# Pool-side waiting in the spike loop of the spiking feed-forward block, with a small Pool scratch operation

A Trainium2 kernel in raw Bass, reviewed for correctness before it was run.

## The reference

~~~python
import numpy as np
import jax
import jax.numpy as jnp
def _softmax(x, axis=-1):
    return jax.nn.softmax(x, axis=axis)
def _gelu(x):
    return jax.nn.gelu(x, approximate=True)
def _silu(x):
    return jax.nn.silu(x)
def _sigmoid(x):
    return jax.nn.sigmoid(x)
def _layernorm(x, axis=-1, eps=1e-05):
    m = jnp.mean(x, axis=axis, keepdims=True)
    v = jnp.var(x, axis=axis, keepdims=True)
    return (x - m) / jnp.sqrt(v + eps)
def _scatter_add(tgt, idx, src, axis=0):
    return tgt.at[idx].add(src)
def _segment_sum(src, seg, n):
    return jax.ops.segment_sum(src, seg, n)
kernel_name = 'mk_flamingo_gated_d2_seqx_r8_2a051a'
def setup_inputs(seed: int=0):
    np.random.seed(seed)
    _w = jnp.asarray
    def _rec_inputs():
        import jax
        import jax.numpy as jnp
        _rk = jax.random.key(seed)
        x = -0.0002928 + 1 * jax.random.normal(jax.random.fold_in(_rk, 1), (64, 128, 128), jnp.float32)
        _lenS = 128 - jax.random.randint(jax.random.fold_in(_rk, 7), (64,), 0, max(1, 128 // 4) + 1, jnp.int32)
        _lenS2 = 77 - jax.random.randint(jax.random.fold_in(_rk, 8), (64,), 0, max(1, 77 // 4) + 1, jnp.int32)
        _ctx_1024P = jax.random.normal(jax.random.fold_in(_rk, 11), (64, 16, 128), jnp.float32)
        _ctx_1024c = jax.random.dirichlet(jax.random.fold_in(_rk, 511), 0.3 * jnp.ones((16,), jnp.float32), (64, 77))
        _ctx_1024t = jnp.einsum('bsk,bkd->bsd', _ctx_1024c, _ctx_1024P)
        _ctx_1024t = _ctx_1024t * jax.lax.rsqrt(jnp.mean(jnp.square(_ctx_1024t)) + 1e-12) * 0.953939
        ctx_1024 = -1.39393e-06 + 0.999914 * (_ctx_1024t + 0.3 * jax.random.normal(jax.random.fold_in(_rk, 611), (64, 77, 128), jnp.float32))
        _validS = jnp.arange(128)[None, :] < _lenS[:, None]
        _validS2 = jnp.arange(77)[None, :] < _lenS2[:, None]
        _causal = jnp.tril(jnp.ones((128, 128), dtype=bool))
        mask_BxS2_bf1 = jnp.ones((64, 77), dtype=bool)
        _g = jax.random.normal(jax.random.fold_in(_rk, 9001), (2, 2), jnp.float32)
        _g = jnp.sign(_g) * jnp.maximum(jnp.abs(_g), 1.0) + (_g == 0) * 1.0
        g_xattn = _g[0]
        g_ffn = _g[1]
        return (x, ctx_1024, mask_BxS2_bf1, g_xattn, g_ffn)
    x, ctx_1024, mask_BxS2_bf1, g_xattn, g_ffn = _rec_inputs()
    def _L0_xattn_setup():
        import jax, jax.numpy as jnp
        import numpy as np
        HEADS = 16
        DIM_HEAD = 64
        QUERY_DIM = 128
        CTX_DIM = 128
        INNER = HEADS * DIM_HEAD
        key = jax.random.key(seed)
        ks = jax.random.split(key, 7)
        B, N, M = (2, 256, 256)
        s = 0.02
        return {'x': jax.random.normal(ks[0], (B, N, QUERY_DIM), dtype=jnp.float32), 'context': jax.random.normal(ks[1], (B, M, CTX_DIM), dtype=jnp.float32), 'Wq': jax.random.normal(ks[2], (QUERY_DIM, INNER), dtype=jnp.float32) * s, 'Wk': jax.random.normal(ks[3], (CTX_DIM, INNER), dtype=jnp.float32) * s, 'Wv': jax.random.normal(ks[4], (CTX_DIM, INNER), dtype=jnp.float32) * s, 'Wo': jax.random.normal(ks[5], (INNER, QUERY_DIM), dtype=jnp.float32) * s, 'bo': jnp.zeros((QUERY_DIM,), dtype=jnp.float32)}
    _L0_xattn_all = _L0_xattn_setup()
    _L0_xattn_in = {k: v for k, v in _L0_xattn_all.items() if k in ('Wq', 'Wk', 'Wv', 'Wo', 'bo')}
    del _L0_xattn_all
    def _L0_ffn_setup():
        import jax, jax.numpy as jnp
        import numpy as np
        def _ste(w, w_q):
            return w + jax.lax.stop_gradient(w_q - w)
        def quantize_w8_per(w, axis):
            amax = jnp.clip(jnp.max(jnp.abs(w), axis=axis, keepdims=True), 1e-08, None)
            scale = 127.0 / amax
            w_q = jnp.clip(jnp.round(w * scale), -128.0, 127.0) / scale
            return _ste(w, w_q)
        def quantize_a16(x):
            amax = jnp.clip(jnp.max(jnp.abs(x)), 1e-08, None)
            scale = 32767.0 / amax
            x_q = jnp.clip(jnp.round(x * scale), -32768.0, 32767.0) / scale
            return _ste(x, x_q)
        key = jax.random.key(seed)
        k1, k2, k3 = jax.random.split(key, 3)
        d_model, d_ff = (128, 512)
        x = jax.random.normal(k1, (4, 256, d_model), dtype=jnp.float32)
        W_in = jax.random.normal(k2, (d_model, d_ff), dtype=jnp.float32) / np.sqrt(d_model)
        b_in = jnp.zeros((d_ff,), dtype=jnp.float32)
        W_out = jax.random.normal(k3, (d_ff, d_model), dtype=jnp.float32) / np.sqrt(d_ff)
        b_out = jnp.zeros((d_model,), dtype=jnp.float32)
        return {'x': x, 'W_in': W_in, 'b_in': b_in, 'W_out': W_out, 'b_out': b_out}
    _L0_ffn_all = _L0_ffn_setup()
    _L0_ffn_in = {k: v for k, v in _L0_ffn_all.items() if k in ('W_in', 'b_in', 'W_out', 'b_out')}
    del _L0_ffn_all
    def _L1_xattn_setup():
        import jax, jax.numpy as jnp
        import numpy as np
        HEADS = 16
        DIM_HEAD = 64
        SCALE = DIM_HEAD ** (-0.5)
        key = jax.random.key(seed)
        ks = jax.random.split(key, 6)
        B, Nq, Nkv, D = (4, 256, 128, 128)
        inner = HEADS * DIM_HEAD
        return {'x': jax.random.normal(ks[0], (B, Nq, D), dtype=jnp.float32), 'context': jax.random.normal(ks[1], (B, Nkv, D), dtype=jnp.float32), 'mask': jnp.ones((B, Nkv), dtype=bool), 'Wq': jax.random.normal(ks[2], (inner, D), dtype=jnp.float32) * D ** (-0.5), 'Wkv': jax.random.normal(ks[3], (2 * inner, D), dtype=jnp.float32) * D ** (-0.5), 'Wout': jax.random.normal(ks[4], (D, inner), dtype=jnp.float32) * inner ** (-0.5), 'b_out': jnp.zeros((D,), dtype=jnp.float32)}
    _L1_xattn_all = _L1_xattn_setup()
    _L1_xattn_in = {k: v for k, v in _L1_xattn_all.items() if k in ('Wq', 'Wkv', 'Wout', 'b_out')}
    del _L1_xattn_all
    def _L1_ffn_setup():
        import jax, jax.numpy as jnp
        import numpy as np
        import math
        BETA = 0.9
        THRESHOLD = 1.0
        NUM_STEPS = 5
        ALPHA = 2.0
        @jax.custom_vjp
        def spike_fn(u):
            return (u > 0).astype(u.dtype)
        def _spike_fwd(u):
            return (spike_fn(u), u)
        def _spike_bwd(u, g):
            s = jnp.pi / 2.0 * ALPHA * u
            return (g * (ALPHA / 2.0) / (1.0 + s * s),)
        spike_fn.defvjp(_spike_fwd, _spike_bwd)
        key = jax.random.key(seed)
        k1, k2, k3 = jax.random.split(key, 3)
        n_embd = 128
        x = jax.random.normal(k1, (4, 256, n_embd), dtype=jnp.float32)
        W_fc = jax.random.normal(k2, (4 * n_embd, n_embd), dtype=jnp.float32) / math.sqrt(n_embd)
        W_proj = jax.random.normal(k3, (n_embd, 4 * n_embd), dtype=jnp.float32) / math.sqrt(4 * n_embd)
        return {'x': x, 'W_fc': W_fc, 'W_proj': W_proj}
    _L1_ffn_all = _L1_ffn_setup()
    _L1_ffn_in = {k: v for k, v in _L1_ffn_all.items() if k in ('W_fc', 'W_proj')}
    del _L1_ffn_all
    return {'x': x, 'ctx_1024': ctx_1024, 'mask_BxS2_bf1': mask_BxS2_bf1, 'g_xattn': g_xattn, 'g_ffn': g_ffn, 'L0_xattn_Wq': _L0_xattn_in['Wq'], 'L0_xattn_Wk': _L0_xattn_in['Wk'], 'L0_xattn_Wv': _L0_xattn_in['Wv'], 'L0_xattn_Wo': _L0_xattn_in['Wo'], 'L0_xattn_bo': _L0_xattn_in['bo'], 'L0_ffn_W_in': _L0_ffn_in['W_in'], 'L0_ffn_b_in': _L0_ffn_in['b_in'], 'L0_ffn_W_out': _L0_ffn_in['W_out'], 'L0_ffn_b_out': _L0_ffn_in['b_out'], 'L1_xattn_Wq': _L1_xattn_in['Wq'], 'L1_xattn_Wkv': _L1_xattn_in['Wkv'], 'L1_xattn_Wout': _L1_xattn_in['Wout'], 'L1_xattn_b_out': _L1_xattn_in['b_out'], 'L1_ffn_W_fc': _L1_ffn_in['W_fc'], 'L1_ffn_W_proj': _L1_ffn_in['W_proj']}
def reference(x, ctx_1024, mask_BxS2_bf1, g_xattn, g_ffn, L0_xattn_Wq, L0_xattn_Wk, L0_xattn_Wv, L0_xattn_Wo, L0_xattn_bo, L0_ffn_W_in, L0_ffn_b_in, L0_ffn_W_out, L0_ffn_b_out, L1_xattn_Wq, L1_xattn_Wkv, L1_xattn_Wout, L1_xattn_b_out, L1_ffn_W_fc, L1_ffn_W_proj):
    import jax
    import jax.numpy as jnp
    def _L0_xattn_ref(x, context, Wq, Wk, Wv, Wo, bo):
        import jax, jax.numpy as jnp
        import numpy as np
        HEADS = 16
        DIM_HEAD = 64
        QUERY_DIM = 128
        CTX_DIM = 128
        INNER = HEADS * DIM_HEAD
        B, N, _ = x.shape
        M = context.shape[1]
        scale = DIM_HEAD ** (-0.5)
        q = (x @ Wq).reshape(B, N, HEADS, DIM_HEAD).transpose(0, 2, 1, 3)
        k = (context @ Wk).reshape(B, M, HEADS, DIM_HEAD).transpose(0, 2, 1, 3)
        v = (context @ Wv).reshape(B, M, HEADS, DIM_HEAD).transpose(0, 2, 1, 3)
        sim = jnp.einsum('bhid,bhjd->bhij', q, k) * scale
        attn = jax.nn.softmax(sim, axis=-1)
        out = jnp.einsum('bhij,bhjd->bhid', attn, v)
        out = out.transpose(0, 2, 1, 3).reshape(B, N, INNER)
        return out @ Wo + bo
    def _L0_ffn_ref(x, W_in, b_in, W_out, b_out):
        import jax, jax.numpy as jnp
        import numpy as np
        def _ste(w, w_q):
            return w + jax.lax.stop_gradient(w_q - w)
        def quantize_w8_per(w, axis):
            amax = jnp.clip(jnp.max(jnp.abs(w), axis=axis, keepdims=True), 1e-08, None)
            scale = 127.0 / amax
            w_q = jnp.clip(jnp.round(w * scale), -128.0, 127.0) / scale
            return _ste(w, w_q)
        def quantize_a16(x):
            amax = jnp.clip(jnp.max(jnp.abs(x)), 1e-08, None)
            scale = 32767.0 / amax
            x_q = jnp.clip(jnp.round(x * scale), -32768.0, 32767.0) / scale
            return _ste(x, x_q)
        W_in_sim = quantize_w8_per(W_in, axis=0)
        W_out_sim = quantize_w8_per(W_out, axis=1)
        x_sim = quantize_a16(x)
        hidden = jax.nn.gelu(x_sim @ W_in_sim + b_in, approximate=False)
        hidden_sim = quantize_a16(hidden)
        out = hidden_sim @ W_out_sim + b_out
        return out
    def _L1_xattn_ref(x, context, mask, Wq, Wkv, Wout, b_out):
        import jax, jax.numpy as jnp
        import numpy as np
        HEADS = 16
        DIM_HEAD = 64
        SCALE = DIM_HEAD ** (-0.5)
        B, Nq, _ = x.shape
        Nkv = context.shape[1]
        q = x @ Wq.T
        kv = context @ Wkv.T
        k, v = jnp.split(kv, 2, axis=-1)
        q = q.reshape(B, Nq, HEADS, DIM_HEAD).transpose(0, 2, 1, 3)
        k = k.reshape(B, Nkv, HEADS, DIM_HEAD).transpose(0, 2, 1, 3)
        v = v.reshape(B, Nkv, HEADS, DIM_HEAD).transpose(0, 2, 1, 3)
        sim = jnp.einsum('bhid,bhjd->bhij', q, k) * SCALE
        max_neg = -jnp.finfo(sim.dtype).max
        sim = jnp.where(mask[:, None, None, :], sim, max_neg)
        attn = jax.nn.softmax(sim, axis=-1)
        out = jnp.einsum('bhij,bhjd->bhid', attn, v)
        out = out.transpose(0, 2, 1, 3).reshape(B, Nq, HEADS * DIM_HEAD)
        return out @ Wout.T + b_out
    def _L1_ffn_ref(x, W_fc, W_proj):
        import jax, jax.numpy as jnp
        import numpy as np
        import math
        BETA = 0.9
        THRESHOLD = 1.0
        NUM_STEPS = 5
        ALPHA = 2.0
        @jax.custom_vjp
        def spike_fn(u):
            return (u > 0).astype(u.dtype)
        def _spike_fwd(u):
            return (spike_fn(u), u)
        def _spike_bwd(u, g):
            s = jnp.pi / 2.0 * ALPHA * u
            return (g * (ALPHA / 2.0) / (1.0 + s * s),)
        spike_fn.defvjp(_spike_fwd, _spike_bwd)
        h = jnp.square(jax.nn.relu(jnp.einsum('bsd,fd->bsf', x, W_fc)))
        y = jnp.einsum('bsf,df->bsd', h, W_proj)
        def step(mem, _):
            reset = jax.lax.stop_gradient(spike_fn(mem - THRESHOLD))
            mem_new = BETA * mem + y - reset * THRESHOLD
            spk = spike_fn(mem_new - THRESHOLD)
            return (mem_new, spk)
        mem0 = jnp.zeros_like(y)
        _, spks = jax.lax.scan(step, mem0, None, length=NUM_STEPS)
        return jnp.sum(spks, axis=0) / NUM_STEPS
    x = x + jnp.tanh(g_xattn[0]) * _L0_xattn_ref(_layernorm(x, axis=-1), ctx_1024, L0_xattn_Wq, L0_xattn_Wk, L0_xattn_Wv, L0_xattn_Wo, L0_xattn_bo)
    x = x + jnp.tanh(g_ffn[0]) * _L0_ffn_ref(_layernorm(x, axis=-1), L0_ffn_W_in, L0_ffn_b_in, L0_ffn_W_out, L0_ffn_b_out)
    x = x + jnp.tanh(g_xattn[1]) * _L1_xattn_ref(_layernorm(x, axis=-1), ctx_1024, mask_BxS2_bf1, L1_xattn_Wq, L1_xattn_Wkv, L1_xattn_Wout, L1_xattn_b_out)
    x = x + jnp.tanh(g_ffn[1]) * _L1_ffn_ref(_layernorm(x, axis=-1), L1_ffn_W_fc, L1_ffn_W_proj)
    return x
_drawn_inputs = setup_inputs
def setup_inputs(seed=0):
    import zlib
    import numpy as np
    out = dict(_drawn_inputs(seed))
    spreads = {'g_ffn': (-1.0, 0.6),
     'L0_xattn_bo': (0.0, 0.1),
     'L0_ffn_b_in': (0.0, 0.1),
     'L0_ffn_b_out': (0.0, 0.1),
     'L1_xattn_b_out': (0.0, 0.1)}
    factors = {'L0_xattn_Wq': 8.0, 'L0_xattn_Wk': 8.0}
    for name, (base, spread) in spreads.items():
        noise = np.random.default_rng([zlib.crc32(name.encode()), seed]).standard_normal(out[name].shape)
        drawn = base * np.exp(spread * noise) if base else spread * noise
        out[name] = jnp.asarray(drawn.astype(out[name].dtype))
    for name, factor in factors.items():
        out[name] = (out[name] * factor).astype(out[name].dtype)
    return out
~~~

## The kernel before

This version passed the check below.

Parts that the change does not touch are left out, as marked.

~~~python
from contextlib import ExitStack
import concourse.bass as bass
import concourse.mybir as mybir
F32 = mybir.dt.float32
F32R = mybir.dt.float32r
BF16 = mybir.dt.bfloat16
U8 = mybir.dt.uint8
ALU = mybir.AluOpType
ACT = mybir.ActivationFunctionType
X_AXIS = mybir.AxisListType.X
BATCH, QUERIES, KEYS, CH = 64, 128, 77, 128
HEADS, HEAD_DIM, FF = 16, 64, 512
INNER = HEADS * HEAD_DIM
GROUP = 4
GROUPS = BATCH // GROUP
PAIR = 2 * GROUP
HK = HEADS * KEYS
CHUNKS = -(-HK // 128)
LAST = HK - 128 * (CHUNKS - 1)
KEYCOLS = GROUP * KEYS
KEYPAD = KEYS + 1
UNITS = [(0, 6), (6, 12), (12, 16)]
BANKS3 = [(0, 4), (4, 8), (8, CHUNKS)]
FC = FF // 128
INNER_CHUNKS = INNER // 128
EPS = 1e-5
ROUND = 1.5 * 2.0 ** 23
MASKED = 2.0 ** 100
STEPS, BETA, THRESHOLD = 5, 0.9, 1.0
def wait(engine, sem, value):
    if not isinstance(value, int) or value > 0:
        engine.wait_ge(sem, value)
def settle(engine, p):
    engine.wait_ge(p["const"], 4)
def wait_alone(engine, p, sem, value):
    if not isinstance(value, int):
        value = engine.snap(value)
        engine.wait_ge(p["const"], 4)
    wait(engine, sem, value)
def carry(nc, p):
    nc.vector.memset(p["tick"][:, :], 0.0)
def columns(n0, n1):
    return 128 * n0, min(128 * n1, HK)
def fold_weights(nc, ctx, p, layer, w):
    names = ["q", "k", "v", "o"]
    turn = [n for n in names if n in w["turn"]]
    with ExitStack() as tmp:
        raw = {n: tmp.enter_context(nc.sbuf_tensor(f"w_raw_{n}{layer}", [128, INNER], F32)) for n in names}
        hd = {n: (tmp.enter_context(nc.sbuf_tensor(f"w_hd_{n}{layer}", [128, INNER_CHUNKS, 128], F32))[:, :, :]
                  if n in turn else raw[n][:, :].rearrange("p (j c) -> p j c", c=CH)) for n in names}
        gcol = tmp.enter_context(nc.sbuf_tensor(f"gcol{layer}", [128, 1], F32))
        borow = tmp.enter_context(nc.sbuf_tensor(f"borow{layer}", [128, CH], F32))
        banks = [tmp.enter_context(nc.psum_tensor(f"fold_bank{layer}_{i}", [128, 4, 128], F32)) for i in range(4)]
        sem = {n: tmp.enter_context(nc.semaphore(f"{n}_{layer}")) for n in
               ("w_q", "w_k", "w_v", "w_o", "gate_in", "bias_in", "turned", "turned_out", "folded", "hi_done",
                "lo_done", "gate_done")}
        block = tmp.enter_context(nc.Block())
        @block.sync
        def _(sp):
            for n in names:
                src = w[n] if n in turn else w[n].rearrange("(j p) c -> p j c", p=128)
                dst = raw[n][:, :] if n in turn else hd[n]
                sp.dma_start(dst, src).then_inc(sem["w_" + n], 16)
            if layer == 0:
                for c in range(4):
                    n = BATCH // 4
                    sp.dma_start(p["X"][:, n * c:n * c + n, :],
                                 w["x"][n * c:n * c + n].rearrange("b q d -> q b d")).then_inc(p["x_in"][c], 16)
        @block.gpsimd
        def _(pool):
            if layer == 0:
                nc.gpsimd.memset(p["ident"][:, :], 0.0).then_inc(p["const"], 1)
                nc.gpsimd.memset(p["identb"][:, :], 0.0).then_inc(p["const"], 1)
                nc.gpsimd.memset(p["half"][:, :], -0.5)
                nc.gpsimd.memset(p["ones"][:, :], 1.0)
                nc.gpsimd.memset(p["onesb"][:, :], 1.0)
                pool.wait_ge(p["const"], 2)
                for m in (p["ident"], p["identb"]):
                    nc.gpsimd.affine_select(out=m[:, :], in_=m[:, :], compare_op=ALU.not_equal, fill=1.0, base=0,
                                            pattern=[[-1, 128]], channel_multiplier=1).then_inc(p["const"], 1)
        @block.tensor
        def _(pe):
            pe.wait_ge(p["const"], 4)
            bank = 0
            for n in turn:
                pe.wait_ge(sem["w_" + n], 16)
                for half in range(2):
                    wait(pe, sem["turned_out"], bank - 1)
                    for j in range(4):
                        c = 4 * half + j
                        last = nc.tensor.transpose(banks[bank % 2][:, j, :], raw[n][:, 128 * c:128 * c + 128],
                                                   p["ident"][:, :])
                    last.then_inc(sem["turned"], 1)
                    bank += 1
            for n in names:
                pe.wait_ge(sem["w_" + n], 16)
            pe.wait_ge(sem["turned_out"], 2 * len(turn))
            for n, (left, right) in enumerate((("k", "q"), ("v", "o"))):
                for half in range(2):
                    step = 2 * n + half
                    wait(pe, sem["lo_done"], 2 * (step - 1))
                    for j in range(4):
                        for odd in range(2):
                            rows = slice(64 * odd, 64 * odd + 64)
                            last = nc.tensor.matmul(banks[2 * (step % 2) + odd][:, j, :],
                                                    hd[left][rows, 4 * half + j, :], hd[right][rows, 4 * half + j, :],
                                                    start=True, stop=True)
                    last.then_inc(sem["folded"], 1)
        @block.scalar
        def _(act):
            act.dma_start(gcol[:, :], w["gate"].partition_broadcast(128)).then_inc(sem["gate_in"], 16)
            act.dma_start(borow[:, :], w["bias"].partition_broadcast(128)).then_inc(sem["bias_in"], 16)
# ... lines 113 to 144 left out
def attention(nc, p, layer, ctx_dram, mask_dram):
    stats_after = layer == 0
    with ExitStack() as s:
        def sb(name, shape, dt=F32):
            return s.enter_context(nc.sbuf_tensor(f"{name}_{layer}", shape, dt))
        def ps(name, shape):
            return s.enter_context(nc.psum_tensor(f"{name}_{layer}", shape, F32))
        def sem(name):
            return s.enter_context(nc.semaphore(f"{name}_{layer}"))
        C = sb("C", [KEYPAD, 2, GROUP, CH])
        Chi = sb("Chi", [128, 2, KEYCOLS], F32R)
        Clo = sb("Clo", [128, 2, KEYCOLS], F32R)
        G = sb("G", [128, 2, GROUP, HEADS, KEYS])
        VT = sb("VT", [128, 2, GROUP, HK])
        V = sb("V", [128, CHUNKS, CH])
        E = [sb(f"E{i}", [128, HEADS, KEYS]) for i in range(2)]
        PT = sb("PT", [128, CHUNKS, QUERIES])
        XN = sb("XN", [128, GROUP, CH])
        XT = sb("XT", [128, 2, GROUP, QUERIES])
        BN = sb("BN", [128, GROUP, 6])
        MV = sb("MV", [128, GROUP, 2])
        MV2 = sb("MV2", [128, GROUP, 2])
        VE = sb("VE", [128, GROUP])
        RS = sb("RS", [128, GROUP])
        MX = sb("MX", [128, HEADS])
        SM = sb("SM", [128, HEADS])
        RC = sb("RC", [128, 2, HEADS])
        if layer == 1:
            M8 = sb("M8", [1, 2, KEYCOLS], U8)
            MB = sb("MB", [1, 2, KEYCOLS], BF16)
# ... lines 175 to 189 left out
        block = s.enter_context(nc.Block())
        def run(engine, slot):
            for k in range(PAIR):
                slot(k, k)
            with engine.Fori(1, BATCH // PAIR - 1) as i:
                for k in range(PAIR):
                    slot(i * PAIR + k, k)
# ... lines 197 to 199 left out
        def later(t, n):
            return not isinstance(t, int) or t + n < BATCH
        def earlier(t, n):
            return not isinstance(t, int) or t - n >= 0
        @block.sync
        def _(sp):
# ... lines 206 to 222 left out
        def _(pe):
# ... lines 224 to 253 left out
            def slot(t, k):
                half, b, g = k // GROUP, k % GROUP, (k // GROUP if isinstance(t, int) and t < PAIR else None)
                cur, prev = later(t, 0), earlier(t, 1)
                group = (t - b) // GROUP if isinstance(t, int) else (t - k) // GROUP + half
                nxt = cur and later(t, GROUP - b)
                made_before = 4 * GROUP + t * 4
# ... lines 260 to 265 left out
                def scores(u):
                    if not cur:
                        return
                    if u == 0 and b == 0:
# ... lines 270 to 274 left out
                    if layer == 1:
                        if u == 0 and b == 0:
                            pe.wait_ge(bias_ready, group + 1)
                        bias = MB[0:1, half, b * KEYS:(b + 1) * KEYS].unsqueeze(1).to_broadcast(
                            [1, h1 - h0, KEYS])
                        nc.tensor.matmul(out, p["onesb"][0:1, :], bias, start=True, stop=False)
                    nc.tensor.matmul(out, XT[:, half, b, :], G[:, half, b, h0:h1, :].rearrange("p h k -> p (h k)"),
                                     start=layer == 0, stop=True).then_inc(score_ready, 1)
                prev_half, prev_b = ((k - 1) % PAIR) // GROUP, (k - 1) % GROUP
                def turn_values(n):
                    if not prev:
                        return
                    c0, c1 = BANKS3[n]
# ... lines 288 to 298 left out
                def turn_probs(n):
                    if not prev:
                        return
                    c0, c1 = BANKS3[n]
# ... lines 303 to 314 left out
                def weigh(n):
                    if not prev:
                        return
                    c0, c1 = BANKS3[n]
# ... lines 319 to 359 left out
        def _(act):
# ... lines 361 to 380 left out
            def slot(t, k):
                half, b = k // GROUP, k % GROUP
                cur, prev = later(t, 0), earlier(t, 1)
                group = (t - b) // GROUP if isinstance(t, int) else (t - k) // GROUP + half
                nxt = cur and later(t, GROUP - b)
                def pair_out(j):
# ... lines 387 to 422 left out
        def _(dve):
# ... lines 424 to 429 left out
            def mask_bias(g, half, landed):
                dve.wait_ge(m_in[half], landed)
                wait(dve, score_ready, (g - 1) * 3 * GROUP)
                nc.vector.tensor_scalar(MB[0:1, half, :], M8[0:1, half, :], MASKED, -MASKED,
                                        ALU.mult, ALU.add).then_inc(bias_ready, 1)
            def statistics(g):
                carry(nc, p)
# ... lines 437 to 445 left out
                wait(dve, rs_done, g)
                nc.vector.tensor_scalar(VE[:, :], MV[:, :, 1], EPS, None, ALU.add).then_inc(ve_done, 1)
            def normalise(g):
                dve.wait_ge(rs_done, g + 1)
# ... lines 450 to 481 left out
            def slot(t, k):
                half, b = k // GROUP, k % GROUP
                cur, prev = later(t, 0), earlier(t, 1)
                group = (t - b) // GROUP if isinstance(t, int) else (t - k) // GROUP + half
                nxt = cur and later(t, GROUP - b)
                def row_max(u):
# ... lines 488 to 510 left out
                def residual(back):
                    dve.wait_ge(out_ready, t - back + 1)
                    dve.wait_ge(xb_done, (t - back - (b - back) % GROUP) // GROUP + 1 if isinstance(t, int)
                                else (group if b >= back else group - 1) + 1)
                    row = p["X"][:, t - back, :]
                    nc.vector.scalar_tensor_tensor(out=row, in0=pO[:, 0:CH], scalar=p["gate"][:, 0:1], in1=row,
                                                   op0=ALU.mult, op1=ALU.add).then_inc(x_done, 1)
                row_max(0)
                if earlier(t, 2):
# ... lines 520 to 539 left out
                if cur:
                    dve.wait_ge(exp_done, (t + 1) * 3)
                    nc.vector.tensor_reduce(SM[:, :], E[k % 2][:, :, :], X_AXIS, ALU.add).then_inc(sum_done, 1)
                    dve.wait_ge(sum_done, t + 1)
                    nc.vector.reciprocal(RC[:, k % 2, :], SM[:, :]).then_inc(recip_done, 1)
                else:
                    dve.wait_ge(out_ready, BATCH)
                    row = p["X"][:, BATCH - 1, :]
                    nc.vector.scalar_tensor_tensor(out=row, in0=pO[:, 0:CH], scalar=p["gate"][:, 0:1], in1=row,
                                                   op0=ALU.mult, op1=ALU.add).then_inc(x_done, 1)
                    if stats_after:
                        dve.wait_ge(x_done, BATCH)
                        statistics_after(GROUPS - 1)
            def slot_with_loads(t, k):
                if layer == 0 and isinstance(t, int) and t == PAIR - 1:
                    for c in range(1, 4):
                        dve.wait_ge(p["x_in"][c], 16)
                slot(t, k)
            run(dve, slot_with_loads)
        @block.gpsimd
        def _(pool):
            def inverse_deviation(g):
                pool.wait_ge(ve_done, g + 1)
                wait(pool, xn_done, g)
                nc.gpsimd.tensor_tensor(RS[:, :], VE[:, :], p["half"][:, 0:GROUP], ALU.pow).then_inc(rs_done, 1)
            def add_bias(g):
                pool.wait_ge(xn_done, g + 1)
                rows = p["X"][:, bass.ds(g * GROUP, GROUP), :]
                nc.gpsimd.tensor_tensor(rows, rows, p["gbias"][:, :].unsqueeze(1).to_broadcast([128, GROUP, CH]),
                                        ALU.add).then_inc(xb_done, 1)
            inverse_deviation(0)
            add_bias(0)
            def slot(t, k):
                half, b = k // GROUP, k % GROUP
                cur = later(t, 0)
                group = (t - b) // GROUP if isinstance(t, int) else (t - k) // GROUP + half
                nxt = cur and later(t, GROUP - b)
                if b == 0 and nxt:
# ... lines 578 to 580 left out
                if cur:
                    pool.wait_ge(recip_done, t + 1)
                    for n in range(2):
                        h0, h1 = n * HEADS // 2, (n + 1) * HEADS // 2
                        e = E[k % 2][:, h0:h1, :]
                        nc.gpsimd.tensor_tensor(e, e, RC[:, k % 2, h0:h1].unsqueeze(2).to_broadcast([128, h1 - h0, KEYS]),
                                                ALU.mult).then_inc(prob_ready, 1)
            run(pool, slot)
def quantised_ffn(nc, p, w):
    with ExitStack() as s:
        def sb(name, shape, dt=F32):
            return s.enter_context(nc.sbuf_tensor(name, shape, dt))
        def sem(name):
            return s.enter_context(nc.semaphore(name))
        HID = sb("HID", [128, GROUPS, FC, 512])
        WIN = sb("WIN", [128, FF], BF16)
        WOUT = sb("WOUT", [128, FC, CH])
# ... lines 598 to 606 left out
        with ExitStack() as q:
            wi = q.enter_context(nc.sbuf_tensor("wi", [128, FF], F32))
            wr = q.enter_context(nc.sbuf_tensor("wr", [128, FC, 128], F32))
            wq = q.enter_context(nc.sbuf_tensor("wq", [128, FC, 128], BF16))
            am = q.enter_context(nc.sbuf_tensor("am", [128, 2, FC], F32))
            sc = q.enter_context(nc.sbuf_tensor("sc", [128, 2, FC], F32))
            inv = q.enter_context(nc.sbuf_tensor("inv", [128, 2, FC], F32))
            gcol = q.enter_context(nc.sbuf_tensor("gcol_f0", [128, 1], F32))
            brow = q.enter_context(nc.sbuf_tensor("brow_f0", [128, CH], F32))
            var = q.enter_context(nc.sbuf_tensor("var", [128, BATCH], F32))
            up = q.enter_context(nc.sbuf_tensor("up", [128, BATCH], F32))
            down = q.enter_context(nc.sbuf_tensor("down", [128, BATCH], F32))
            col = q.enter_context(nc.sbuf_tensor("col", [128, 4], F32))
            pW = q.enter_context(nc.psum_tensor("pW", [128, FC, 128], F32))
            pB = q.enter_context(nc.psum_tensor("pB", [128, FF], BF16))
            pA = q.enter_context(nc.psum_tensor("pA", [128, 512], F32))
            pC = q.enter_context(nc.psum_tensor("pC", [128, 512], F32))
            d = {n: q.enter_context(nc.semaphore(f"f0_{n}")) for n in ("wi", "wo", "g", "b", "bi")}
            turned, back, step, root, tanh, turned_max, spread = (
                q.enter_context(nc.semaphore(f"f0_{n}")) for n in
# ... lines 627 to 643 left out
            def _(pe):
# ... lines 645 to 650 left out
                pe.wait_ge(step, 6)
                nc.tensor.matmul(pC[:, 0:1], p["ones"][0:1, :], col[0:1, 2:3], start=True, stop=True
                                 ).then_inc(spread, 1)
                pe.wait_ge(step, 13)
# ... lines 655 to 658 left out
            def _(dve):
                count = [0]
                def done(ins):
                    count[0] += 1
                    ins.then_inc(step, 1)
                    dve.wait_ge(step, count[0])
                done(nc.vector.tensor_scalar(var[:, :], p["mv"][:, :, 1], EPS, None, ALU.add))
                nc.vector.tensor_tensor(up[:, :], p["rowmax"][:, :], p["mv"][:, :, 0], ALU.subtract)
                done(nc.vector.tensor_tensor(down[:, :], p["mv"][:, :, 0], p["rowmin"][:, :], ALU.subtract))
# ... lines 668 to 687 left out
                for c in range(FC):
                    nc.vector.tensor_scalar(wr[:, c, :], pW[:, c, :], sc[:, 0, c:c + 1], ROUND, ALU.mult, ALU.add)
                    nc.vector.tensor_scalar(WOUT[:, c, :], WOUT[:, c, :], sc[:, 1, c:c + 1], ROUND, ALU.mult, ALU.add)
                nc.vector.reciprocal(inv[:, :, :], sc[:, :, :])
                nc.vector.drain()
# ... lines 693 to 703 left out
        with ExitStack() as q:
            XN = [q.enter_context(nc.sbuf_tensor(f"u_xn{i}", [128, GROUP, CH], F32)) for i in range(2)]
            XQ = [q.enter_context(nc.sbuf_tensor(f"u_xq{i}", [128, GROUP, CH], F32)) for i in range(2)]
            HI = [q.enter_context(nc.sbuf_tensor(f"u_hi{i}", [128, 512], BF16)) for i in range(2)]
            LO = [q.enter_context(nc.sbuf_tensor(f"u_lo{i}", [128, 512], BF16)) for i in range(2)]
            pX = [q.enter_context(nc.psum_tensor(f"u_px{i}", [128, 512], F32)) for i in range(2)]
            pU = [q.enter_context(nc.psum_tensor(f"u_pu{i}", [128, 512], F32)) for i in range(FC)]
            xn_ready, added, xq_ready, xq_turned, hi_out, lo_out, up_ready, gelu_done, biased = (
                q.enter_context(nc.semaphore("u_" + n)) for n in
                ("xn_ready", "added", "xq_ready", "xq_turned", "hi_out", "lo_out", "up_ready", "gelu_done", "biased"))
            block = q.enter_context(nc.Block())
            def pairs(engine, step):
                with engine.Fori(0, GROUPS // 2 - 1) as i:
                    for half in range(2):
                        step(i * 2 + half, half)
                for half in range(2):
                    step(GROUPS - 2 + half, half)
            def more(g):
                return not isinstance(g, int) or g + 1 < GROUPS
            @block.tensor
            def _(pe):
# ... lines 725 to 750 left out
            def _(act):
                def high(g, half):
                    act.wait_ge(xq_turned, g + 1)
                    if not isinstance(g, int) or g >= 2:
                        act.wait_ge(up_ready, (g - 1) * FC)
                    nc.scalar.activation(HI[half][:, :], pX[half][:, :], ACT.Copy).then_inc(hi_out, 1)
# ... lines 757 to 772 left out
            def _(dve):
                def quantise(g, half):
                    if not isinstance(g, int) or g >= 2:
                        dve.wait_ge(xq_turned, g - 1)
                    for b in range(GROUP):
# ... lines 778 to 782 left out
                    nc.vector.tensor_scalar(XN[half][:, :, :], XN[half][:, :, :], sx[:, 0:1], ROUND,
                                            ALU.mult, ALU.add).then_inc(added, 1)
                    dve.wait_ge(added, g + 1)
                    nc.vector.tensor_scalar(XQ[half][:, :, :], XN[half][:, :, :], ROUND, None,
                                            ALU.subtract).then_inc(xq_ready, 1)
                def low(g, half):
                    dve.wait_ge(hi_out, g + 1)
                    if not isinstance(g, int) or g >= 2:
                        dve.wait_ge(up_ready, (g - 1) * FC)
                    nc.vector.tensor_tensor(LO[half][:, :], pX[half][:, :], HI[half][:, :],
# ... lines 793 to 800 left out
                def step(g, half):
                    if more(g):
                        low(g + 1, 1 - half)
                    if not isinstance(g, int) or g + 2 < GROUPS:
                        quantise(g + 2, half)
                    largest(g)
# ... lines 807 to 811 left out
                for half in range(2):
                    step(GROUPS - 2 + half, half)
            @block.gpsimd
            def _(pool):
                with pool.Fori(0, GROUPS) as g:
                    pool.wait_ge(xn_ready, g + 1)
                    rows = p["X"][:, bass.ds(g * GROUP, GROUP), :]
                    nc.gpsimd.tensor_tensor(rows, rows, gbias[:, :].unsqueeze(1).to_broadcast([128, GROUP, CH]),
                                            ALU.add)
        with ExitStack() as q:
            HQ = [q.enter_context(nc.sbuf_tensor(f"d_hq{i}", [128, FC, 512], F32)) for i in range(2)]
            col = q.enter_context(nc.sbuf_tensor("d_col", [128, 4], F32))
            pA = q.enter_context(nc.psum_tensor("d_pA", [128, 512], F32))
            pC = q.enter_context(nc.psum_tensor("d_pC", [128, 512], F32))
            pD = [q.enter_context(nc.psum_tensor(f"d_pd{i}", [128, 512], F32)) for i in range(2)]
            step_, turned_max, spread, added, hq_ready, down_ready, x_done = (
                q.enter_context(nc.semaphore("d_" + n)) for n in
# ... lines 829 to 831 left out
            def _(pe):
                pe.wait_ge(step_, 1)
                nc.tensor.transpose(pA[0:1, 0:128], col[:, 0:1], p["ident"][:, :]).then_inc(turned_max, 1)
                pe.wait_ge(step_, 3)
                nc.tensor.matmul(pC[:, 0:1], p["ones"][0:1, :], col[0:1, 2:3], start=True, stop=True
                                 ).then_inc(spread, 1)
                def step(g, half):
                    pe.wait_ge(hq_ready, g + 1)
                    if not isinstance(g, int) or g >= 2:
                        pe.wait_ge(x_done, g - 1)
                    for b in range(GROUP):
# ... lines 843 to 853 left out
            def _(dve):
# ... lines 855 to 868 left out
                def quantise(g, half):
                    if not isinstance(g, int) or g >= 2:
                        dve.wait_ge(down_ready, g - 1)
                    nc.vector.tensor_scalar(HQ[half][:, :, :], HID[:, g, :, :], sh[:, 0:1], ROUND,
                                            ALU.mult, ALU.add).then_inc(added, 1)
                    dve.wait_ge(added, g + 1)
                    nc.vector.tensor_scalar(HQ[half][:, :, :], HQ[half][:, :, :], ROUND, None,
                                            ALU.subtract).then_inc(hq_ready, 1)
                def residual(g, half):
                    dve.wait_ge(down_ready, g + 1)
                    rows = p["X"][:, bass.ds(g * GROUP, GROUP), :].rearrange("p b d -> p (b d)")
                    nc.vector.scalar_tensor_tensor(out=rows, in0=pD[half][:, :], scalar=small[:, 0:1], in1=rows,
                                                   op0=ALU.mult, op1=ALU.add).then_inc(x_done, 1)
                quantise(0, 0)
                quantise(1, 1)
# ... lines 884 to 889 left out
def spiking_ffn(nc, p, w, out_dram):
    with ExitStack() as s:
        def sb(name, shape, dt=F32):
            return s.enter_context(nc.sbuf_tensor("s_" + name, shape, dt))
        def ps(name, shape):
            return s.enter_context(nc.psum_tensor("s_" + name, shape, F32))
        def sem(name):
            return s.enter_context(nc.semaphore("s_" + name))
# ... lines 898 to 900 left out
        WP = sb("WP", [128, FC, CH])
        gcol, gate = sb("gcol", [128, 1]), sb("gate", [128, 1])
        BN, MV, VE, RS = sb("BN", [128, GROUP, 6]), sb("MV", [128, 2, GROUP, 2]), sb("VE", [128, GROUP]), sb("RS", [128, GROUP])
        XC = sb("XC", [128, GROUP, CH])
        XN = sb("XN", [128, GROUP, CH])
        Xhi = [sb(f"Xhi{i}", [128, 512], F32R) for i in range(2)]
        Xlo = [sb(f"Xlo{i}", [128, 512], F32R) for i in range(2)]
        R = [sb(f"R{i}", [128, FC, 512]) for i in range(2)]
        R2 = [sb(f"R2{i}", [128, FC, 512]) for i in range(2)]
        Y = [sb(f"Y{i}", [128, 512]) for i in range(2)]
        MEM = [sb(f"MEM{i}", [128, 512]) for i in range(2)]
        SPK = [sb(f"SPK{i}", [128, 512], BF16) for i in range(2)]
        O = [sb(f"O{i}", [128, GROUP, CH]) for i in range(2)]
# ... lines 914 to 922 left out
        up_ready, relu_done, square_done, y_ready, y_out, o_ready = (sem(n) for n in (
            "up_ready", "relu_done", "square_done", "y_ready", "y_out", "o_ready"))
        leaked, mem_done, spiked, counted = (sem(n) for n in ("leaked", "mem_done", "spiked", "counted"))
        stored = [sem("stored0"), sem("stored1")]
        block = s.enter_context(nc.Block())
        LATER = STEPS - 1
        def run(engine, step):
            for half in range(2):
                step(half, half)
            with engine.Fori(1, GROUPS // 2 - 1) as i:
                for half in range(2):
                    step(i * 2 + half, half)
            for half in range(2):
                step(GROUPS - 2 + half, half)
        def has(g, n):
            return not isinstance(g, int) or 0 <= g + n < GROUPS
        @block.sync
        def _(sp):
# ... lines 941 to 952 left out
        def _(pe):
# ... lines 954 to 989 left out
            def count(g):
                for k in range(STEPS):
                    if k == 0:
                        wait(pe, o_ready, g)
                    pe.wait_ge(spiked, g * STEPS + k + 1)
                    nc.tensor.matmul(pC[:, :], p["identb"][:, :], SPK[k % 2][:, :], start=k == 0,
                                     stop=k == LATER).then_inc(counted, 1)
            pe.wait_ge(w_hi, 2)
            pe.wait_ge(w_lo, 1)
# ... lines 999 to 1009 left out
        def _(act):
# ... lines 1011 to 1034 left out
            def step(g, half):
# ... lines 1036 to 1038 left out
                if has(g, -2):
                    act.wait_ge(spiked, (g - 2) * STEPS + 1)
                    act.wait_ge(mem_done, (g - 2) * LATER + 1)
                nc.scalar.activation(Y[half][:, :], pY[half][:, :], ACT.Copy).then_inc(y_out, 1)
# ... lines 1043 to 1046 left out
        def _(dve):
            dve.wait_ge(w_hi, 1)
            nc.vector.tensor_tensor(Flo[:, :], pU[0][:, :], Fhi[:, :].bitcast(F32), ALU.subtract).then_inc(w_lo, 1)
            dve.wait_ge(tanh, 1)
            nc.vector.tensor_scalar(gate[:, :], gate[:, :], 1.0 / STEPS, None, ALU.mult)
            def norm(g, half):
                carry(nc, p)
# ... lines 1054 to 1061 left out
                    last = nc.vector.bn_aggr(MV[:, half, b, :], BN[:, b, :])
                last.then_inc(mv_done, 1)
                dve.wait_ge(mv_done, g + 1)
                wait(dve, rs_done, g)
                nc.vector.tensor_scalar(VE[:, :], MV[:, half, :, 1], EPS, None, ALU.add).then_inc(ve_done, 1)
            def x_lo(g, half):
                dve.wait_ge(xhi_out, g + 1)
                if has(g, -2):
                    dve.wait_ge(up_ready, (g - 1) * FC)
                nc.vector.tensor_tensor(Xlo[half][:, :], pX[:, :], Xhi[half][:, :].bitcast(F32),
                                        ALU.subtract).then_inc(xlo_out, 1)
            def spikes(g, half):
                dve.wait_ge(y_out, g + 1)
                mem = Y[half]
                for k in range(LATER):
                    step = g * LATER + k
                    wait(dve, mem_done, step)
                    nc.vector.scalar_tensor_tensor(out=pM[:, :], in0=mem[:, :], scalar=BETA, in1=pY[half][:, :],
                                                   op0=ALU.mult, op1=ALU.add).then_inc(leaked, 1)
                    dve.wait_ge(leaked, step + 1)
                    if k >= 2:
                        dve.wait_ge(spiked, g * STEPS + k)
                    else:
                        wait(dve, spiked, g * STEPS + (k - 1))
                    nc.vector.scalar_tensor_tensor(out=MEM[k % 2][:, :], in0=mem[:, :], scalar=THRESHOLD,
                                                   in1=pM[:, :], op0=ALU.is_gt, op1=ALU.subtract,
                                                   reverse1=True).then_inc(mem_done, 1)
                    mem = MEM[k % 2]
            def store(g, half):
                dve.wait_ge(counted, (g + 1) * STEPS)
                if has(g, -2):
                    dve.wait_ge(stored[half], (g - half) * 8)
                nc.vector.scalar_tensor_tensor(
                    out=O[half][:, :, :].rearrange("p b d -> p (b d)"), in0=pC[:, :], scalar=gate[:, 0:1],
                    in1=p["X"][:, bass.ds(g * GROUP, GROUP), :].rearrange("p b d -> p (b d)"),
                    op0=ALU.mult, op1=ALU.add).then_inc(o_ready, 1)
            norm(0, 0)
            norm(1, 1)
            x_lo(0, 0)
            def step(g, half):
                if has(g, 1):
                    x_lo(g + 1, 1 - half)
                if has(g, 2):
                    norm(g + 2, half)
                if has(g, -1):
                    store(g + (-1), 1 - half)
                spikes(g, half)
            run(dve, step)
            store(GROUPS - 1, 1)
        @block.gpsimd
        def _(pool):
            def normalise(g, half):
                pool.wait_ge(ve_done, g + 1)
                wait(pool, xn_done, g)
                nc.gpsimd.tensor_tensor(RS[:, :], VE[:, :], p["half"][:, 0:GROUP], ALU.pow).then_inc(rs_done, 1)
                pool.wait_ge(mv_done, g + 1)
                nc.gpsimd.tensor_tensor(XC[:, :, :], p["X"][:, bass.ds(g * GROUP, GROUP), :],
                                        MV[:, half, :, 0:1].to_broadcast([128, GROUP, CH]),
                                        ALU.subtract).then_inc(xc_done, 1)
                pool.wait_ge(rs_done, g + 1)
                pool.wait_ge(xc_done, g + 1)
                wait(pool, xt_turned, g)
                nc.gpsimd.tensor_tensor(XN[:, :, :], XC[:, :, :], RS[:, :].unsqueeze(2).to_broadcast([128, GROUP, CH]),
                                        ALU.mult).then_inc(xn_done, 1)
            def spike(g, half):
                for k in range(STEPS):
                    if k == 0:
                        mem, ready, number = Y[half], y_out, g + 1
                    else:
                        mem, ready, number = MEM[(k - 1) % 2], mem_done, g * LATER + k
                    wait_alone(pool, p, counted, g * STEPS + (k - 1))
                    wait_alone(pool, p, ready, number)
                    nc.gpsimd.tensor_scalar(SPK[k % 2][:, :], mem[:, :], THRESHOLD, None, ALU.is_gt).then_inc(spiked, 1)
            normalise(0, 0)
            normalise(1, 1)
            def step(g, half):
                spike(g, half)
                if has(g, 2):
                    normalise(g + 2, half)
            run(pool, step)
def program(nc, a, out):
    with ExitStack() as s:
        def sb(name, shape, dt=F32):
            return s.enter_context(nc.sbuf_tensor(name, shape, dt))
        p = {
            "X": sb("X", [128, BATCH, CH]), "ident": sb("ident", [128, 128]), "identb": sb("identb", [128, 128], BF16),
            "ones": sb("ones", [1, 128]), "tick": sb("tick", [128, 1]), "onesb": sb("onesb", [1, 128], BF16), "half": sb("half", [128, GROUP]),
            "gate": sb("gate", [128, 1]), "gbias": sb("gbias", [128, CH]), "mv": sb("mv", [128, BATCH, 2]),
            "rowmax": sb("rowmax", [128, BATCH]), "rowmin": sb("rowmin", [128, BATCH]),
            "x_in": [s.enter_context(nc.semaphore(f"x_in{c}")) for c in range(4)],
            "const": s.enter_context(nc.semaphore("const")),
        }
        def folded(layer, w, mask):
            with ExitStack() as f:
                for n in ("Ahi", "Alo", "Bhi", "Blo"):
                    p[n] = f.enter_context(nc.sbuf_tensor(f"{n}{layer}", [128, HEADS, 128], F32R))
                fold_weights(nc, f, p, layer, w)
                attention(nc, p, layer, a["ctx_1024"], mask)
        folded(0, {"q": a["L0_xattn_Wq"], "k": a["L0_xattn_Wk"], "v": a["L0_xattn_Wv"], "o": a["L0_xattn_Wo"],
                   "turn": "qkv", "bias": a["L0_xattn_bo"], "gate": a["g_xattn"][0:1], "x": a["x"]}, None)
        quantised_ffn(nc, p, {"W_in": a["L0_ffn_W_in"], "b_in": a["L0_ffn_b_in"], "W_out": a["L0_ffn_W_out"],
                              "b_out": a["L0_ffn_b_out"], "gate": a["g_ffn"][0:1]})
        folded(1, {"q": a["L1_xattn_Wq"], "k": a["L1_xattn_Wkv"][0:INNER], "v": a["L1_xattn_Wkv"][INNER:2 * INNER],
                   "o": a["L1_xattn_Wout"], "turn": "o", "bias": a["L1_xattn_b_out"], "gate": a["g_xattn"][1:2]},
               a["mask_BxS2_bf1"])
        spiking_ffn(nc, p, {"W_fc": a["L1_ffn_W_fc"], "W_proj": a["L1_ffn_W_proj"], "gate": a["g_ffn"][1:2]}, out)
def kernel(**inputs):
    import numpy as _np
    import concourse.bacc as _bacc
    from concourse import mybir as _mybir
    from concourse.bass_utils import run_bass_kernel_spmd as _run
    nc = _bacc.Bacc("TRN2", target_bir_lowering=False, num_devices=1)
    arrays, aps = {}, {}
    for name, value in inputs.items():
        v = _np.ascontiguousarray(value)
        if v.dtype == _np.bool_:
            v = v.view(_np.uint8).reshape(1, -1)
        arrays[f"in_{name}"] = v
        aps[name] = nc.dram_tensor(f"in_{name}", v.shape, _mybir.dt.from_np(v.dtype), kind="ExternalInput").ap()
    out = nc.dram_tensor("out_0", (BATCH, QUERIES, CH), _mybir.dt.float32, kind="ExternalOutput").ap()
    program(nc, aps, out)
    r = _run(nc, [arrays], core_ids=[0])
    return r.results[0]["out_0"]
~~~

## The change

The spike comparison on the Pool engine waited through a helper that snapped each loop-dependent count and added an always-satisfied wait on `const`. The new code issues the two waits directly, input-ready first and buffer-free second, and follows them with a one-column Pool addition into a scratch tensor. That small instruction takes the waits, so the wide threshold comparison behind it carries none. The aim is a shorter Pool instruction sequence in each of the five spike steps, with the results unchanged.

~~~diff
--- before.py
+++ after.py
@@ -31,15 +31,12 @@
     if not isinstance(value, int) or value > 0:
         engine.wait_ge(sem, value)
 def settle(engine, p):
     engine.wait_ge(p["const"], 4)
-def wait_alone(engine, p, sem, value):
-    if not isinstance(value, int):
-        value = engine.snap(value)
-        engine.wait_ge(p["const"], 4)
-    wait(engine, sem, value)
 def carry(nc, p):
     nc.vector.memset(p["tick"][:, :], 0.0)
+def carry_pool(nc, p):
+    nc.gpsimd.tensor_tensor(p["tock"][:, :], p["half"][:, 0:1], p["half"][:, 0:1], ALU.add)
 def columns(n0, n1):
     return 128 * n0, min(128 * n1, HK)
 def fold_weights(nc, ctx, p, layer, w):
     names = ["q", "k", "v", "o"]
@@ -1128,10 +1125,11 @@
                     if k == 0:
                         mem, ready, number = Y[half], y_out, g + 1
                     else:
                         mem, ready, number = MEM[(k - 1) % 2], mem_done, g * LATER + k
-                    wait_alone(pool, p, counted, g * STEPS + (k - 1))
-                    wait_alone(pool, p, ready, number)
+                    pool.wait_ge(ready, number)
+                    wait(pool, counted, g * STEPS + (k - 1))
+                    carry_pool(nc, p)
                     nc.gpsimd.tensor_scalar(SPK[k % 2][:, :], mem[:, :], THRESHOLD, None, ALU.is_gt).then_inc(spiked, 1)
             normalise(0, 0)
             normalise(1, 1)
             def step(g, half):
@@ -1144,9 +1142,9 @@
         def sb(name, shape, dt=F32):
             return s.enter_context(nc.sbuf_tensor(name, shape, dt))
         p = {
             "X": sb("X", [128, BATCH, CH]), "ident": sb("ident", [128, 128]), "identb": sb("identb", [128, 128], BF16),
-            "ones": sb("ones", [1, 128]), "tick": sb("tick", [128, 1]), "onesb": sb("onesb", [1, 128], BF16), "half": sb("half", [128, GROUP]),
+            "ones": sb("ones", [1, 128]), "tick": sb("tick", [128, 1]), "tock": sb("tock", [128, 1]), "onesb": sb("onesb", [1, 128], BF16), "half": sb("half", [128, GROUP]),
             "gate": sb("gate", [128, 1]), "gbias": sb("gbias", [128, CH]), "mv": sb("mv", [128, BATCH, 2]),
             "rowmax": sb("rowmax", [128, BATCH]), "rowmin": sb("rowmin", [128, BATCH]),
             "x_in": [s.enter_context(nc.semaphore(f"x_in{c}")) for c in range(4)],
             "const": s.enter_context(nc.semaphore("const")),
~~~

## The check

The check is the build for the chip, then a run in the instruction-level simulator with its race detector on. The run must end, and the outputs must be finite and agree with the reference within bounds. The ways it can end:

A. it passes
B. a data race: two accesses to the same memory (SBUF, PSUM or DRAM) that nothing orders, a PSUM bank conflict among them
C. a semaphore race: a wait that different increments can meet, or an increment or clear that is not ordered with a wait and can change what the wait sees
D. deadlock or hang: instructions wait on each other for ever, whether the build finds the cycle, the simulator stops, or the run times out
E. NaN or inf turns up in an output or on the way
F. wrong values: finite, but they differ from the reference by more than the check allows
G. a read of memory that was never written or still holds another tile's data, or an access out of bounds
H. the build refuses the kernel: no space, an operand or instruction that the hardware rules do not allow, or a check of the builder such as low-precision accumulation
I. the chip stops the program with an error

## The review, before the run

**What changes.** Only `spike` in `spiking_ffn` changes its instruction stream. `program` gains one [128, 1] fp32 tensor, `tock`.

**Counts.** The thresholds are unchanged; only their order is swapped.
- For k = 0 the input wait is `y_out` at g+1. For k ≥ 1 it is `mem_done` at 4g+k.
- The buffer wait is `counted` at 5g+k-1. At g = 0 this gives -1 and 0 for k = 0 and 1, and `wait` skips both.
- Both waits had to pass before and still must, so swapping them cannot create a new cycle.
- DVE's MEM write at k ≥ 2 needs `spiked` at 5g+k, and PE's count at k needs 5g+k+1. `spiked` is still incremented once per step, by the comparison only. `carry_pool` increments nothing.

**SPK reuse.** SPK[k%2] is rewritten after `counted` ≥ 5g+k-1, so the count of step k-2 has read it. Across groups, at k = 0, 5g-1 covers step 3 of the previous group, which used SPK[1]. SPK[0] at step 4 of that group is the fifth count, 5g, and needs closer reading.
- Group g, k = 0 writes SPK[0]. Its last reader was count k = 4 of group g-1, which makes `counted` 5g, while the wait asks for 5g-1.
- DVE's `store(g-1)` waits for `counted` ≥ 5g but precedes only `spikes(g)`, which k = 0 does not wait on. The Pool k = 0 step waits on `y_out`, an ACT copy of pY.
- This threshold is identical in the passing version, so the change introduces nothing here. PE or ACT code that is not shown may order it.

**Inheritance of the waits.** The waits now precede `carry_pool`, and the comparison follows it in the same queue. Pool is strict FIFO per core, so the comparison cannot start ahead of an instruction that is still blocked. Other code already lets one wait cover several later instructions.

**`half` as input.** It is memset once on Pool in the layer-0 fold, before the `const` increments that other engines wait for. Everything later only reads it, and RS already uses it as an exponent. The read is initialised and ordered.

**`tock`, the least trusted place.** Only Pool writes it, nobody reads it, and it is separate from DVE's `tick`, so there is no cross-engine conflict. The open point is Pool against itself.
- At step k the waits prove SPK(k-2) complete: `counted` ≥ 5g+k-1 implies `spiked` ≥ 5g+k-1, and `mem_done` gives no more than that.
- The `tock` write of step k-1 is therefore ordered before that of step k by program order alone.
- Between groups, `normalise` waits on `rs_done`, which closes the pair wherever it runs.
- The kernel takes care over same-engine read-after-write, as in `pool.wait_ge(p["const"], 2)` before `affine_select`. It also leaves same-engine write-after-write on PE unsynchronised: the mask-bias matmul and the score matmul write the same `out` with no wait between.
- The `tock` pair is pure write-after-write, on the same partitions and hence the same Q7 cores, with identical values and a 512-column comparison between. A detector that demands a semaphore even here would report it. One that accepts in-order writes would not.

**Build.** `tock` adds 4 bytes per partition. The largest phase that can be totalled, `HID` at 128 KiB plus about 36 KiB of persistent tensors and the `HQ` pair, is under 190 KiB against about 208 KiB usable. The add is fp32, SBUF only, on matching [128, 1] shapes. Register-valued waits in groups of two or three already occur on Pool in `normalise`, so dropping `snap` asks for nothing new. No call to `wait_alone` is visible outside `spike`.

**Numerics.** The comparison, its input and its output dtype are unchanged. `tock` holds -1.0 and reaches no output.

Chances: A 52, B 37, C 2, D 3, E 0, F 1, G 1, H 3, I 1.

Forecast: A

## The result

The version failed with a data race.

~~~text
RaceCondition: Single-core race (core 0)
WRITE(tock) without proper synchronization with prior op WRITE(tock) which is Pool instruction #356, but this WRITE is only synchronized with Pool instructions through #355.
Prior Instruction I-10976 :  PL TensorTensor wait:S[s_y_out]>=1 out=[dt.float32@tock_set:[[1, 128], [1, 1]]] in=[dt.float32@half_set:[[4, 128], [1, 1]], dt.float32@half_set:[[4, 128], [1, 1]]] op=AluOpType.add 
Current Instruction I-10979 :  PL TensorTensor wait:S[s_mem_done]>=1 out=[dt.float32@tock_set:[[1, 128], [1, 1]]] in=[dt.float32@half_set:[[4, 128], [1, 1]], dt.float32@half_set:[[4, 128], [1, 1]]] op=AluOpType.add 
~~~

## The repair

A later version passed the same check. Against the failing version:

~~~diff
--- before.py
+++ after.py
@@ -28,20 +28,20 @@
 MASKED = 2.0 ** 100
 STEPS, BETA, THRESHOLD = 5, 0.9, 1.0
 def wait(engine, sem, value):
     if not isinstance(value, int) or value > 0:
         engine.wait_ge(sem, value)
 def settle(engine, p):
     engine.wait_ge(p["const"], 4)
 def carry(nc, p):
     nc.vector.memset(p["tick"][:, :], 0.0)
-def carry_pool(nc, p):
-    nc.gpsimd.tensor_tensor(p["tock"][:, :], p["half"][:, 0:1], p["half"][:, 0:1], ALU.add)
+def carry_pool(nc, p, k):
+    nc.gpsimd.tensor_tensor(p["tock"][:, k:k + 1], p["half"][:, 0:1], p["half"][:, 0:1], ALU.add)
 def columns(n0, n1):
     return 128 * n0, min(128 * n1, HK)
 def fold_weights(nc, ctx, p, layer, w):
     names = ["q", "k", "v", "o"]
     turn = [n for n in names if n in w["turn"]]
     with ExitStack() as tmp:
         raw = {n: tmp.enter_context(nc.sbuf_tensor(f"w_raw_{n}{layer}", [128, INNER], F32)) for n in names}
         hd = {n: (tmp.enter_context(nc.sbuf_tensor(f"w_hd_{n}{layer}", [128, INNER_CHUNKS, 128], F32))[:, :, :]
                   if n in turn else raw[n][:, :].rearrange("p (j c) -> p j c", c=CH)) for n in names}
@@ -1122,34 +1122,34 @@
                                         ALU.mult).then_inc(xn_done, 1)
             def spike(g, half):
                 for k in range(STEPS):
                     if k == 0:
                         mem, ready, number = Y[half], y_out, g + 1
                     else:
                         mem, ready, number = MEM[(k - 1) % 2], mem_done, g * LATER + k
                     pool.wait_ge(ready, number)
                     wait(pool, counted, g * STEPS + (k - 1))
-                    carry_pool(nc, p)
+                    carry_pool(nc, p, k)
                     nc.gpsimd.tensor_scalar(SPK[k % 2][:, :], mem[:, :], THRESHOLD, None, ALU.is_gt).then_inc(spiked, 1)
             normalise(0, 0)
             normalise(1, 1)
             def step(g, half):
                 spike(g, half)
                 if has(g, 2):
                     normalise(g + 2, half)
             run(pool, step)
 def program(nc, a, out):
     with ExitStack() as s:
         def sb(name, shape, dt=F32):
             return s.enter_context(nc.sbuf_tensor(name, shape, dt))
         p = {
             "X": sb("X", [128, BATCH, CH]), "ident": sb("ident", [128, 128]), "identb": sb("identb", [128, 128], BF16),
-            "ones": sb("ones", [1, 128]), "tick": sb("tick", [128, 1]), "tock": sb("tock", [128, 1]), "onesb": sb("onesb", [1, 128], BF16), "half": sb("half", [128, GROUP]),
+            "ones": sb("ones", [1, 128]), "tick": sb("tick", [128, 1]), "tock": sb("tock", [128, STEPS]), "onesb": sb("onesb", [1, 128], BF16), "half": sb("half", [128, GROUP]),
             "gate": sb("gate", [128, 1]), "gbias": sb("gbias", [128, CH]), "mv": sb("mv", [128, BATCH, 2]),
             "rowmax": sb("rowmax", [128, BATCH]), "rowmin": sb("rowmin", [128, BATCH]),
             "x_in": [s.enter_context(nc.semaphore(f"x_in{c}")) for c in range(4)],
             "const": s.enter_context(nc.semaphore("const")),
         }
         def folded(layer, w, mask):
             with ExitStack() as f:
                 for n in ("Ahi", "Alo", "Bhi", "Blo"):
                     p[n] = f.enter_context(nc.sbuf_tensor(f"{n}{layer}", [128, HEADS, 128], F32R))
~~~

## Which parts matter

Each of these was run through the same check:

- only the part of the repair at lines 1146 to 1146 (from `"ones": sb("ones", [1, 128]), "tick": sb("tick", [128, 1]), "tock": sb`) of the failing version: was refused by the build ("AssertionError: tensor_tensor free size mismatch: AP[0] has 5 elements per partition, AP[1] has 1 elements per partition /   line 928, in run: step(half, half) /   line 1136, in step: spike(g, half)")
- the repair without its part at lines 1146 to 1146 (from `"ones": sb("ones", [1, 128]), "tick": sb("tick", [128, 1]), "tock": sb`) of the failing version: was refused by the build ("IndexError: slice (Some(1), Some(2), None) for dimension 1 is out of range [0, 1] for [128, 1] /   line 928, in run: step(half, half) /   line 1136, in step: spike(g, half)")

## Why

**The lines at fault.** `carry_pool` writes the whole of `p["tock"][:, :]`, one column, and increments no semaphore. `spike` calls it in every one of its five steps, so any two successive calls write the same bytes. Within a group nothing but Pool's program order orders one such write before the next.

**Which two writes.** The first printed instruction carries `S[s_y_out]>=1`. The threshold there is g+1 with k = 0, so it is group 0, step 0. The second carries `S[s_mem_done]>=1`. That threshold is 4g+k, so it is group 0, step 1.

**What step 1 knows.** The `counted` threshold is 5·0 + (1-1) = 0, which `wait` skips, so only `mem_done` ≥ 1 is left. DVE produces that first increment in `spikes(0)` at its own k = 0. There the guard `wait(dve, spiked, g * STEPS + (k - 1))` asks for -1 and is skipped too.

The chain back from `mem_done` therefore contains no wait on anything Pool did in `spike`. It reaches only earlier Pool work: DVE passes `norm` and `x_lo`, which wait on `rs_done` and `xhi_out`, before `spikes(0)`. The tool says so: synchronised "through #355", while the prior write is #356.

**Not only the first pair.** For step k of group g, `counted` ≥ 5g+k-1 shows the comparisons through step k-2 complete. `mem_done` ≥ 4g+k shows no more, since the DVE write behind it waited for `spiked` at 5g+k-1 at most. So within a group no step proves the previous step's `tock` write done. The message names the first pair alone; that later pairs are open too is worked out here, not printed.

**What the repair does.** `tock` becomes [128, STEPS], and step k writes only `p["tock"][:, k:k + 1]`. Neighbouring steps no longer overlap.

A column is rewritten at the same k one group later. That step waits for `counted` ≥ 5(g+1)+k-1. For k = 0 this is 5g+4, which implies four comparisons of group g, steps 0 to 3, hence its step-0 column write ahead of them in the queue. For k ≥ 1 the threshold is at least 5g+5, which covers the whole of group g. Each rewrite is thus ordered by a wait already in the code.

The repair makes the accesses disjoint or ordered, so it is a real cure of what the checker found and does not hide it.

**What the part runs decide.** The widened `tock` alone is refused for a free-size mismatch, 5 elements against 1. The column index alone is refused as out of range of [128, 1]. The two parts need each other to build. Neither run reached the simulator, so neither isolates the race.

**Lines with nothing to do with it.** The repair keeps the swapped order of the two waits, the removal of `wait_alone` and the unchanged thresholds, and it passes.

**Not settled.** Which source line is #355 is not printed. If waits take no number, it is the multiply into XN of `normalise(1, 1)`. A wait on `spiked` at 5g+k before the old `carry_pool` would also order the writes, at the cost of a stall per step; not run.

## On a chip

Only the checker objects, as far as the code shows: every write stores the same sum of `half` with itself, and no instruction reads `tock`. By the Trainium skill's "GPSIMD Engine Reference" each Q7 core works on its own 16 partitions, so the two writes to one address also come from the same core; the order in which one core's writes land is not stated, and here it would not matter.

## The review in hindsight

The review named the cause and chose another letter. It derived that the `tock` write of step k-1 is "ordered before that of step k by program order alone", called this the least trusted place, and gave B 37.

The step that went wrong is the analogy: the kernel "also leaves same-engine write-after-write on PE unsynchronised". That was one pair of matmuls into PSUM, and it was weighed as evidence of what a detector accepts for Pool writes to SBUF.

Closer evidence was printed. The existing `carry` rewrites `tick` the same way on DVE, but between the second call in one `norm` and the first in the next stands `dve.wait_ge(mv_done, g + 1)`, a wait by DVE on DVE's own increment. Pool does likewise before rewriting RS: `wait(pool, xn_done, g)` waits on Pool's own earlier instruction. The new helper copied the scratch write without such a wait.

The review did note that the `counted` wait is skipped at group 0, step 1, but it did not work out that DVE's `spiked` guard behind the first `mem_done` is skipped as well, nor apply either to `tock`. Its dismissal of deadlock, space and numerics was right.

## What to carry to other kernels

When a change adds a scratch write that nobody reads, treat it as any other buffer: find the previous write of the same bytes and the wait that proves it complete. Here program order on one Pool queue did not satisfy the race detector, even for identical values. Compute the thresholds for the first steps, where waits at zero or below are skipped. Before relying on a column per step, check that the waits already present cover the distance to the next use of that column.
